# A change to a kernel

A Trainium2 kernel in Tile. Each change is traced through the code before it is run; then its result is given, and at the end why.

## The inputs

From the reference program:

~~~python
kernel_name = 'mk_adaln_d1_jaxref_r4_69b49a'
~~~

The reference program's inputs, by name, type and shape:

~~~text
L0_attn_out: float32 [4, 2048, 256]
L0_attn_Ww: float32 [256, 256]
L0_attn_Wr: float32 [256, 256]
L0_attn_decay: float32 [4]
L0_attn_log_alpha: float32 [4]
L0_ffn_w1_w: float32 [1024, 256]
L0_ffn_w1_s: float32 [1024]
L0_ffn_w2_w: float32 [1024, 256]
L0_ffn_w2_s: float32 [1024]
L0_ffn_h1_w: float32 [1024, 1024]
L0_ffn_h1_s: float32 [1024]
L0_ffn_h2_w: float32 [1024, 1024]
L0_ffn_h2_s: float32 [1024]
L0_ffn_w3_w: float32 [256, 1024]
L0_ffn_w3_s: float32 [256]
L0_c: float32 [4, 256]
L0_wmod: float32 [256, 1536]
~~~

## The kernel

This version passes the check below. Parts that the changes do not touch are left out, as marked.

~~~python
from contextlib import ExitStack, contextmanager
import numpy as np
import concourse.bass as bass
import concourse.tile as tile
from concourse import mybir
from concourse._compat import with_exitstack
F32 = mybir.dt.float32
FR = mybir.dt.float32r
BF = mybir.dt.bfloat16
U16 = mybir.dt.uint16
I32 = mybir.dt.int32
AF = mybir.ActivationFunctionType
ALU = mybir.AluOpType
AX = mybir.AxisListType
PSUM = bass.MemoryType.PSUM
DRAM = bass.MemoryType.DRAM
P = 128
C = 64
K = 32
IDENT = 0
KEPT = 128
DIFF, STRICT, PROW, TAIL = (KEPT + n for n in (0, 64, 128, 192))
NCONST = KEPT + 193
def constants():
    i = np.arange(P)
    t = (i % C)[:, None]
    col = np.arange(C)[None, :]
    out = np.zeros((P, NCONST), np.float32)
    out[:, IDENT:IDENT + P] = np.eye(P)
    out[:, DIFF:DIFF + C] = np.maximum(col - t, 0)
    out[:, STRICT:STRICT + C] = col > t
    out[:, PROW:PROW + C] = np.arange(C)
    out[:, TAIL] = C - 1 - i % C
    return out
def over(ap, dim, n):
    shape = list(ap.shape)
    shape.insert(dim, n)
    return ap.unsqueeze(dim).to_broadcast(shape)
class Engine:
    def __init__(self, eng):
        self.eng, self.last = eng, None
    def __getattr__(self, name):
        make = getattr(self.eng, name)
        def call(*args, **kwargs):
            made = make(*args, **kwargs)
            self.last = made.ins
            return made
        return call
@with_exitstack
def adaln_block_kernel(ctx: ExitStack, tc: tile.TileContext, x_in, ww, wr, decay, log_alpha, w1, w2, h1, h2, w3, scol,
                       s3, c_t, wmod, consts, out):
    nc = tc.nc
    B, T, D = x_in.shape
    H = decay.shape[0]
    HID = w1.shape[1]
    NK, NH = D // P, HID // P
    NS = T // C
    NP = NS // 2
    N = 2 * B * C
    EPS = 1e-5
    pe, dve, act, pool, sp = (Engine(e) for e in (nc.tensor, nc.vector, nc.scalar, nc.gpsimd, nc.sync))
    engines = (pe, dve, act, pool, sp)
    @contextmanager
    def stage():
        with ExitStack() as stack:
            for e in engines:
                if e.last is not None:
                    stack.enter_context(tc.issue_after(e.last))
            yield
    cp = ctx.enter_context(tc.tile_pool(name="const", bufs=1))
    ps2 = ctx.enter_context(tc.tile_pool(name="ps2", bufs=2, space=PSUM))
    ps1 = ctx.enter_context(tc.tile_pool(name="ps1", bufs=1, space=PSUM))
    pf = ctx.enter_context(tc.tile_pool(name="pf", bufs=3, space=PSUM))
    dp = ctx.enter_context(tc.tile_pool(name="dram", bufs=1, space=DRAM))
    kept = cp.tile([P, KEPT], F32, name="kept")
    ident = kept[:, IDENT:IDENT + P]
    wwT = cp.tile([P, NK, D], F32, name="wwT")
    wrT = cp.tile([P, 2, NK, D], F32, name="wrT")
    sc = cp.tile([P, 4, NH], F32, name="sc")
    LT = cp.tile([P, 4, C], F32, name="LT")
    NLT = cp.tile([P, 4, C], F32, name="NLT")
    gpT = cp.tile([P, 2, C], F32, name="gpT")
    gtail = cp.tile([P, H], F32, name="gtail")
    gC = cp.tile([P, 2], F32, name="gC")
    mod = cp.tile([P, 6, 2, D], F32, name="mod")
    half = cp.tile([P, 8], F32, name="half")
    SA, CA, GA, SB, CB, GB = range(6)
    fw1 = cp.tile([P, NK, HID], FR, name="fw1")
    fw2 = cp.tile([P, NK, HID], FR, name="fw2")
    fw3 = cp.tile([P, NH, D], FR, name="fw3")
    flag = cp.tile([1, 1], I32, name="flag")
    ys = [cp.tile([P, 2, D], F32, name=f"y{n}") for n in range(6)]
    rks = [cp.tile([P, 2, D], F32, name=f"rk{n}") for n in range(2)]
    keys = [cp.tile([P, 2, 2, 2, C + 1], F32, name=f"keys{n}") for n in range(2)]
    vs = [cp.tile([P, 2, D], F32, name=f"v{n}") for n in range(2)]
    rkgs = [cp.tile([P, 2, 2, 2, C], F32, name=f"rkg{n}") for n in range(2)]
    xn0 = rkgs[0].rearrange("q p n b t -> q (p n b t)").rearrange("q (n d) -> q n d", n=2)
    wkgs = [cp.tile([P, 2, D], F32, name=f"wkg{n}") for n in range(2)]
    hid = cp.tile([P, 2, D], F32, name="hid")
    IT = cp.tile([P, 2, 8, C], F32, name="IT")
    E = cp.tile([P, 2, 8, C], F32, name="E")
    S = cp.tile([P, 2, 4, C], F32, name="S")
    U = cp.tile([P, K, K], F32, name="U")
    Z = cp.tile([P, 16, K], F32, name="Z")
    Dm = cp.tile([P, 2, 8, K], F32, name="Dm")
    firsts = xn0, Dm.rearrange("q s u i -> q (s u i)").rearrange("q (n d) -> q n d", n=2)
    d1 = dp.tile([4, 2, 8, K, K], F32, name="d1")
    d2 = dp.tile([K, 4, 2, 8, K], F32, name="d2")
    fhs = [dp.tile([NH, P, NH, P], F32, name=f"fh{n}") for n in range(2)]
    dve.memset(half, -0.5)
    pool.memset(keys[0], 0.0)
    pool.memset(S, 0.0)
    pool.memset(wkgs[0], 0.0)
    ap = ctx.enter_context(tc.tile_pool(name="att", bufs=1))
    st = ctx.enter_context(tc.tile_pool(name="stats", bufs=2))
    def move(out, in_):
        sp.dma_start(out=out, in_=in_)
    def heads(t):
        return t.rearrange("q n (a d) -> q (n a) d", d=C)
    def load(s):
        for b in range(2):
            move(out=ys[s % 6][C * b:C * b + C], in_=x_in[b::2, s * C:(s + 1) * C, :].rearrange("q t d -> t q d"))
    def moments(s, tag="bs"):
        x = ys[s % 6]
        mv = st.tile([P, 2, 2], F32, tag="mv" + tag, name="mv", bufs=2)
        for n in range(2):
            bs = st.tile([P, 6], F32, tag="bs", name="bs")
            dve.bn_stats(bs, x[:, n, :])
            dve.bn_aggr(mv[:, n, :], bs)
        rs = st.tile([P, 2], F32, tag="rs" + tag, name="rs", bufs=2)
        dve.tensor_scalar(rs, mv[:, :, 1], EPS, None, ALU.add)
        pool.tensor_tensor(rs, rs, half[:, 0:2], ALU.pow)
        return mv, rs
    def modulated(to, s, got, shift, scale):
        x, (mv, rs) = ys[s % 6], got
        for n in range(2):
            dve.scalar_tensor_tensor(to[:, n, :], x[:, n, :], mv[:, n, 0:1], mod[:, scale, n, :], ALU.subtract, ALU.mult)
        for n in range(2):
            dve.scalar_tensor_tensor(to[:, n, :], to[:, n, :], rs[:, n:n + 1], mod[:, shift, n, :], ALU.mult, ALU.add)
    def local_hidden(s, hid, got):
        modulated(hid, s, got, SA, CA)
    def local_squares(hid):
        sq = ap.tile([P, 2, D], F32, tag="xn", name="sq")
        act.activation(sq, hid, AF.Square)
        return sq
    def local_sizes(sq):
        rn = st.tile([P, 8], F32, tag="rn", name="rn")
        dve.tensor_reduce(rn, heads(sq), AX.X, ALU.add)
        dve.tensor_scalar(rn, rn, 1e-24, None, ALU.max)
        pool.tensor_tensor(rn, rn, half, ALU.pow)
        return rn
    def local_units(s, hid, rn):
        pool.tensor_tensor(heads(rks[s % 2]), heads(hid), over(rn, 2, C), ALU.mult)
    def local_residual(s, hid):
        x = ys[s % 6]
        t = ap.tile([P, 2, D], F32, tag="tmp", name="gh")
        pool.tensor_tensor(t, hid, mod[:, GA], ALU.mult)
        pool.tensor_tensor(x, x, t, ALU.add)
    def local_keys(s, hid):
        key, rk = keys[s % 2], rks[s % 2]
        tp = ps2.tile([P, 2, 2, 2, P], F32, tag="a2", name="tp")
        for a, src in enumerate((hid, rk)):
            for p in range(2):
                for n in range(2):
                    pe.transpose(tp[:, a, p, n, :], src[:, n, p * P:(p + 1) * P], ident)
        k4, old = (t.rearrange("q p n b t -> q (p n b) t") for t in (key, keys[1 - s % 2]))
        if s > 0:
            act.copy(k4[:, :, 0:1], old[:, :, C:C + 1])
        act.copy(k4[:, :, 1:C + 1], tp[:, 1].rearrange("q p n (b t) -> q (p n b) t", t=C))
        hT = ap.tile([P, 2, 2, P], F32, tag="hT", name="hT")
        act.copy(hT[:, :, 0, :], tp[:, 0, :, 0, :])
        act.copy(hT[:, :, 1, :].rearrange("q p (b t) -> q p b t", t=C)[:, :, ::-1, :],
                 tp[:, 0, :, 1, :].rearrange("q p (b t) -> q p b t", t=C))
        return hT
    def local_reads(s):
        pool.tensor_tensor(rkgs[s % 2].rearrange("q p n b t -> q p (n b) t"),
                           keys[s % 2].rearrange("q p n b t -> q p (n b) t")[:, :, :, 1:C + 1], over(gpT, 2, 4), ALU.mult)
    def local_shift(s):
        rk, wkg = rks[s % 2], wkgs[s % 2]
        for b in range(2):
            if s > 0:
                move(out=wkg[C * b:C * b + 1], in_=rks[1 - s % 2][C * b + C - 1:C * b + C])
            move(out=wkg[C * b + 1:C * b + C], in_=rk[C * b:C * b + C - 1])
    def local_writes(s):
        w4 = wkgs[s % 2].rearrange("q n (a d) -> q n a d", d=C)
        pool.tensor_tensor(w4, w4, over(over(gtail, 1, 2), 3, C), ALU.mult)
    def local_values(s, hT):
        vp = ps1.tile([P, 2, D], F32, tag="a1", name="vp")
        for n in range(2):
            for k in range(NK):
                pe.matmul(vp[:, n, :], lhsT=hT[:, k, n, :], rhs=wwT[:, k, :], start=k == 0, stop=k == NK - 1)
        act.copy(vs[s % 2], vp)
    def local_grams(s, now=True):
        i, key = s % 2, keys[s % 2]
        G = ps2.tile([P, 2, 2, 256], F32, tag="a2", name="G")
# ... lines 196 to 203 left out
        def mask(m):
            to, at_, by = ((E, 0, NLT), (IT, 1, LT))[m]
            dve.tensor_tensor(to[:, i].rearrange("q (a n) t -> q a n t", n=2), g4[:, :, :, at_:at_ + C], over(by, 2, 2),
                              ALU.mult)
        if now:
            mask(0)
            mask(1)
        return mask
    def local_begin():
        for b in range(2):
            for k in range(2):
                r = slice(C * b + K * k, C * b + K * k + K)
                move(out=d1[2 * b + k].rearrange("s u j i -> j (s u) i"),
                     in_=E.rearrange("q s u i -> q (s u) i")[r, :, K * k:K * k + K])
        for g in range(2):
            move(out=U[C * g:C * g + C], in_=d1.rearrange("x s u j i -> (x s u) j i"))
        pool.memset(Z, 0.0)
        diag = Z.rearrange("q c i -> q (c i)")
        for g in range(2):
            pool.memset(diag[C * g:C * g + C, g::K + 2], 1.0)
    def local_inverse(j):
        n, w = j // 2 + 1, K - 1 - j
        t = ap.tile([P, 16, K], F32, tag="zt", name="zt")
        dve.tensor_tensor(t[:, 0:n, 0:w], Z[:, 0:n, j:j + 1].to_broadcast([P, n, w]), over(U[:, j, j + 1:K], 1, n),
                          ALU.mult)
        dve.tensor_tensor(Z[:, 0:n, j + 1:K], Z[:, 0:n, j + 1:K], t[:, 0:n, 0:w], ALU.add)
    def local_blocks():
        dst = d2.rearrange("(c g) x s u i -> g (x s u) c i", g=2)
        for g in range(2):
            move(out=dst[g], in_=Z[C * g:C * g + C])
        E4 = E.rearrange("q s (a n) i -> q (s a) n i", n=2)
        for b in range(2):
            for k in range(2):
                for n in range(2):
                    r = slice(C * (b ^ n) + K * k, C * (b ^ n) + K * k + K)
                    move(out=E4[r, :, n, K * k:K * k + K],
                         in_=d2[:, 2 * b + k].rearrange("j s (a n) i -> j (s a) n i", n=2)[:, :, n, :])
    def local_diagonal():
        E4, D4 = (t.rearrange("q s (a n) i -> q (s a) n i", n=2) for t in (E, Dm))
        dve.transpose(D4[:, :, 0, :], E4[:, :, 0, 0:K])
        for b in range(2):
            dve.transpose(D4[C * b:C * b + K, :, 1, :], E4[C * (1 - b):C * (1 - b) + K, :, 1, 0:K])
    def local_merge1():
        yp = ps2.tile([P, 2, 512], F32, tag="a2", name="yp")
        for i in range(2):
            for u in range(8):
                for b in range(2):
                    a, e, n, m = C * b, C * (b ^ u % 2), u % 2, (4 * i + u // 2) * K
                    pe.matmul(yp[e + K:e + C, n, m:m + K], lhsT=E[a:a + K, i, u, K:C], rhs=Dm[a:a + K, i, u, :],
                              start=True, stop=True)
        Y = ap.tile([P, 2, 8, K], F32, tag="zt", name="Y")
        for b in range(2):
            r = slice(C * b + K, C * b + C)
            act.copy(Y.rearrange("q s (a n) i -> q n (s a) i", n=2)[r],
                     yp[r, :, 0:8 * K].rearrange("q n (a i) -> q n a i", i=K))
        return Y
    def local_merge2(Y):
        ep = ps1.tile([P, 2, 8, K], F32, tag="a1", name="ep")
        for i in range(2):
            for u in range(8):
                for b in range(2):
                    a = C * b
                    pe.matmul(ep[a:a + K, i, u, :], lhsT=Y[a + K:a + C, i, u, :], rhs=E[a + K:a + C, i, u, K:C],
                              start=True, stop=True)
        for b in range(2):
            r = slice(C * b, C * b + K)
            act.copy(E[r, :, :, K:C], ep[r])
    UNITS = [(p, n, h, b) for p in range(2) for n in range(2) for h in range(2) for b in range(2)]
    BY_NH = [(p, n, h, b) for p in range(2) for b in range(2) for n in range(2) for h in range(2)]
    BY_NB = [(p, n, h, b) for p in range(2) for h in range(2) for n in range(2) for b in (1, 0)]
    def at(p, h):
        return slice(P * p + C * h, P * p + C * h + C)
    def rec_state(s):
        key, rkg, v = keys[s % 2], rkgs[s % 2], vs[s % 2]
        R = ps2.tile([P, 2, 512], F32, tag="a2", name="R")
        O = ps2.tile([P, 2, 512], F32, tag="a2", name="O")
        for p, n, h, b in UNITS:
            r, m = slice(C * h, C * h + C), (2 * n + p) * C
            e = C * (b ^ n)
            pe.matmul(R[e:e + C, h, m:m + C], lhsT=key[r, p, n, b, 0:C], rhs=S[r, b, 2 * p + n, :], start=True, stop=True)
        for p, n, h, b in BY_NH:
            r, o, m = slice(C * h, C * h + C), C * (h ^ n), (2 * p + b) * C
            pe.matmul(O[o:o + C, n, m:m + C], lhsT=S[r, b, 2 * p + n, :], rhs=rkg[r, p, n, b, :], start=True, stop=True)
        by = "q n (p h e) -> q h (n p) e"
        dve.tensor_tensor(v.rearrange(by, p=2, h=2), v.rearrange(by, p=2, h=2),
                          R[:, :, 0:256].rearrange("q h (m e) -> q h m e", e=C), ALU.subtract)
        oT = ap.tile([P, 4, 2, C], F32, tag="oT", name="oT", bufs=2)
        act.copy(oT.rearrange("q (p n) b t -> q n p (b t)", n=2), O[:, :, 0:256].rearrange("q n (p c) -> q n p c", p=2))
        return oT
    def rec_values(s):
        v = vs[s % 2]
        V = ps2.tile([P, 2, 512], F32, tag="a2", name="V")
        for p, n, h, b in BY_NB:
            q, e, u = slice(C * b, C * b + C), C * (b ^ n), 4 * h + 2 * p + n
            pe.matmul(V[q, n, at(p, h)], lhsT=E[e:e + C, s % 2, u, :], rhs=v[e:e + C, n, at(p, h)], start=True, stop=True)
        vn = ap.tile([P, 2, D], F32, tag="vn", name="vn")
        act.copy(vn, V[:, :, 0:D])
        return vn
    def rec_update(s, vn, oT):
        wkg = wkgs[s % 2]
        new = ps2.tile([P, 2, 2, 256], F32, tag="a2", name="new")
        OI, SS = new[:, :, 0, :], new[:, :, 1, :]
# ... lines 306 to 312 left out
        for p in range(2):
            m = slice(2 * p, 2 * p + 2)
            dve.scalar_tensor_tensor(S[:, :, m, :].rearrange("q b m e -> q b (m e)"),
                                     S[:, :, m, :].rearrange("q b m e -> q b (m e)"), gC[:, p:p + 1],
                                     SS[:, :, p * P:(p + 1) * P], ALU.mult, ALU.add)
        new4 = OI.rearrange("q b (m t) -> q m b t", t=C)
        if oT is None:
            oT = ap.tile([P, 4, 2, C], F32, tag="oT", name="oT", bufs=2)
# ... lines 321 to 324 left out
    def rec_out(s, oT):
        ap_ = ps1.tile([P, 2, D], F32, tag="a1", name="ap_")
        for n in range(2):
            for p in range(2):
                pe.matmul(ap_[:, n, :], lhsT=oT[:, 2 * p + n].rearrange("q b t -> q (b t)"), rhs=wrT[:, n, p, :],
                          start=p == 0, stop=p == 1)
        return ap_
    def rec_gain(s, ap_, eng=pool):
        y = ys[s % 6]
        t = ap.tile([P, 2, D], F32, tag="ga", name="ga")
        dve.tensor_tensor(t, ap_, mod[:, GA], ALU.mult)
        eng.tensor_tensor(y, y, t, ALU.add)
    def split(to, a, eng=None):
        act.copy(to[0], a)
        (eng or dve).tensor_tensor(to[1], a, to[0].bitcast(F32), ALU.subtract)
    def ffn_norm(s, got, xn=None):
        xn = ap.tile([P, 2, D], F32, tag="xn", name="xn") if xn is None else xn
        modulated(xn, s, got, SB, CB)
        return xn
    def ffn_turn(s, xn, hs, exact):
        tp = ps1.tile([P, NK, 2, P], F32, tag="a1", name="tpf")
        for k in range(NK):
            for n in range(2):
                pe.transpose(tp[:, k, n, :], xn[:, n, k * P:(k + 1) * P], ident)
        half_ = slice(s % 2 * B * C, (s % 2 + 1) * B * C)
        tp = tp.rearrange("q k n t -> q k (n t)")
        if exact:
            split([hs[:, :, 0, half_], hs[:, :, 1, half_]], tp)
        else:
            act.copy(hs[:, :, 0, half_], tp)
    class Ffn:
        GATED, GELU, LAST = 16, 64, 8
        UNITS = GATED + GELU + LAST
        def __init__(self, g, hs, fp, exact):
            self.g, self.a, self.fp, self.exact = g, hs, fp, exact
            self.parts = 2 if exact else 1
            self.next, self.new, self.coming, self.todo, self.lower, self.at = None, [], [], None, [], 0
        def run(self):
            for n, _ in enumerate(self.fractions()):
                while self.lower and self.lower[0][0] <= n:
                    self.lower.pop(0)[1]()
                self.at = n + 1
                yield
        def fractions(self):
            for o in range(NH):
                yield from self.gated(o)
            for layer in range(2):
                for o in range(NH):
                    yield from self.hidden(layer, o)
            yield from self.last()
        def cost(self, n):
            if n < self.GATED:
                got = (0.75, 0.7 if n == self.GATED - 1 else 0) if n % 2 else (0, 1.3)
            elif n < self.GATED + self.GELU:
                got = (0.75 if n % 4 == 1 else 0, 1.8 if n % 4 == 3 else 0)
            else:
                got = (0.75 if n == self.GATED + self.GELU + 1 or n >= self.UNITS - 3 and n % 2 else 0, 0)
            return 0.92, *got
        def boundary(self, n):
            left = -(n + 1 - self.GATED) % 32
            return 0.92 * left if n >= self.GATED - 4 and 0 < left < 4 else None
        def ring(self, k):
            return self.fp.tile([P, k, P], FR if self.exact else F32, tag="w", name="w", bufs=3)
        def fetch(self, src, o):
            t = self.ring(src.shape[0] // P)
            nc.sync.dma_start(out=t, in_=src[:, o:o + P].rearrange("(k p) o -> p k o", p=P))
            return t
        def acts(self, o):
            if o == 0:
                self.next = self.fp.tile([P, NH, self.parts, N], FR if self.exact else F32, tag="act", name="act")
            to = self.next[:, o, 0, :]
            if self.exact:
                to = self.fp.tile([P, N], F32, tag="raw", name="raw", bufs=4)
            return to
        def done(self, o, to, eng=dve, wait=0):
            if self.exact:
                high, low = (self.next[:, o, n, :] for n in range(2))
                act.copy(high, to)
                self.lower.append((self.at + wait, lambda: eng.tensor_tensor(low, to, high.bitcast(F32), ALU.subtract)))
            if o == NH - 1:
                self.a = self.next
        def product(self, ps, w, units):
            count = w.shape[1] * self.parts
            for m in range(count):
                k, i = divmod(m, self.parts)
                pe.matmul(ps, lhsT=w[:, k, :], rhs=self.a[:, k, i, :], start=m == 0, stop=m == count - 1)
                if (m + 1) * units % count == 0 and m < count - 1:
                    yield
        def gated(self, o):
            pair = []
            for w, src in ((fw1, w1), (fw2, w2)):
                ps = pf.tile([P, N], F32, tag="f", name="ps1")
                w = w[:, :, o * P:o * P + P] if self.exact else self.fetch(src, o * P)
                yield from self.product(ps, w, 1)
                pair.append(ps)
                if len(pair) == 1:
                    to = self.acts(o)
                    act.activation(to, ps, AF.Silu, scale=sc[:, 0, o:o + 1])
                    if self.todo:
                        self.done(*self.todo)
                    yield
            dve.scalar_tensor_tensor(to, pair[1], sc[:, 1, o:o + 1], to, ALU.mult, ALU.mult)
            self.todo = o, to, pool
            if o == NH - 1:
                self.done(o, to, wait=2)
# ... lines 430 to 432 left out
        def stream(self, m):
            if self.exact and m < 2 * NH:
                w = self.ring(NH)
                self.coming.append(w)
                act.dma_start(out=w.bitcast(F32), in_=fhs[m // NH][m % NH])
        def hidden(self, layer, o):
            ps = pf.tile([P, N], F32, tag="f", name="ps2")
            w = self.coming.pop(0) if self.exact else self.fetch((h1, h2)[layer], o * P)
            yield from self.product(ps, w, 4)
            to = self.acts(o)
            act.activation(to, ps, AF.Gelu, scale=sc[:, 2 + layer, o:o + 1])
            self.done(o, to, wait=2)
            self.stream(layer * NH + o + 3)
            yield
        def last(self):
            ps = [pf.tile([P, 2, D], F32, tag="f", name="ps3") for i in range(2)]
            most, count = (NH - 1) * self.parts, NH * self.parts
            def some(i, n, ms):
                at_ = slice((2 * i + n) * P, (2 * i + n + 1) * P)
                for d in (0,) if self.exact else range(0, D, P):
                    w = fw3 if self.exact else self.fetch(w3, d)
                    for m in ms if self.exact else range(count):
                        k, j = divmod(m, self.parts)
                        pe.matmul(ps[i][:, n, d:d + w.shape[2]], lhsT=self.a[:, k, j, at_], rhs=w[:, k, :],
                                  start=m == 0, stop=m == count - 1)
            for i in range(2):
                if self.exact:
                    some(i, 0, range(most))
                yield
                yield
            for i in range(2):
                some(i, 0, range(most, count))
                some(i, 1, range(count))
                t = ap.tile([P, 2, D], F32, tag="gb", name="gb")
                dve.tensor_tensor(t, ps[i], mod[:, GB], ALU.mult)
                self.new.append((2 * self.g + i, t))
                if self.g == NP - 1:
                    self.store(dve)
                yield
                yield
        def store(self, eng):
            s, t = self.new.pop(0)
            y = ys[s % 6]
            eng.tensor_tensor(y, y, t, ALU.add)
            for b in range(2):
                rows = out[b::2, s * C:(s + 1) * C, :].rearrange("q t d -> t q d")
                move(out=rows, in_=y[C * b:C * b + C])
    with tc.tile_pool(name="setup", bufs=1) as su:
        wmv = wmod.rearrange("(k p) o -> p k o", p=P)
        wm = [su.tile([P, NK, 2 * D], F32, name=f"wm{n}") for n in range(3)]
        act.dma_start(out=wm[0], in_=wmv[:, :, 0:2 * D])
        cT = su.tile([P, NK, B], F32, name="cT")
        move(out=cT, in_=c_t.rearrange("(k p) b -> p k b", p=P))
        dec = su.tile([P, 2, H], F32, name="dec")
        move(out=dec[:, 0, :], in_=decay.partition_broadcast(P))
        load(0)
        load(1)
        sk = su.tile([P, NCONST - KEPT], F32, name="sk")
        move(out=sk, in_=consts[:, KEPT:NCONST])
        move(out=kept, in_=consts[:, 0:KEPT])
        move(out=dec[:, 1, :], in_=log_alpha.partition_broadcast(P))
        load(2)
        move(out=wwT, in_=ww.rearrange("(k p) o -> p k o", p=P))
        parts = [(t, w, k) for t, w in ((fw1, w1), (fw2, w2)) for k in range(NK)]
        parts += [(fw3, w3, k) for k in range(0, NH, 4)] + [(fhs[n], w, k) for n, w in enumerate((h1, h2)) for k in range(NH)]
        staged, seen, known, gone = [], [], [], []
        def fetch(count):
            for n in range(count):
                t = su.tile([P, HID], F32, tag="st", name="st", bufs=14)
                _, w, k = parts[len(staged)]
                staged.append(t)
                k2 = HID // w.shape[1]
                act.dma_start(out=t.rearrange("q (k o) -> q k o", k=k2),
                              in_=w[P * k:P * (k + k2), :].rearrange("(k p) o -> p k o", p=P))
        bad = pf.tile([1, 512], F32, tag="f", name="bad")
        ones = su.tile([P, 1], BF, name="ones")
        dve.memset(ones, 1.0)
        def look(count):
            for n in range(len(seen), len(seen) + count):
                with stage():
                    low = su.tile([P, HID], BF, tag="low", name="low", bufs=3)
                    act.copy(low, staged[n].bitcast(U16).rearrange("q (o e) -> q o e", e=2)[:, :, 0])
                seen.append(low)
                if len(seen) - len(known) == 3:
                    counted()
        def counted():
            while len(known) < len(seen):
                n = len(known)
                known.append(n)
                with stage():
                    for m in range(2):
                        pe.matmul(bad, lhsT=ones, rhs=seen[n][:, 512 * m:512 * m + 512], start=n == 0 and m == 0,
                                  stop=n == len(parts) - 1 and m == 1)
        def keep(count):
            for n in range(count):
                at_ = 6 + len(gone)
                to, w, k = parts[at_]
                gone.append(at_)
                with stage():
                    act.dma_start(out=to[:, :, k, :].rearrange("o p c -> p o c"),
                                  in_=staged[at_].rearrange("q (o c) -> q o c", c=P))
        def part(at_, n):
            return sk[:, at_ - KEPT:at_ - KEPT + n]
        sg = su.tile([P, NK * B + H], F32, name="sg")
        gam = sg[:, NK * B:]
        act.activation(sg[:, 0:NK * B], cT.rearrange("q k b -> q (k b)"), AF.Sigmoid)
        act.activation(gam, dec[:, 0, :], AF.Sigmoid)
        scT = su.tile([P, NK, B], F32, name="scT")
        dve.tensor_tensor(scT.rearrange("q k b -> q (k b)"), cT.rearrange("q k b -> q (k b)"), sg[:, 0:NK * B], ALU.mult)
        scb = su.tile([P, NK, B, C], F32, name="scb")
        dve.tensor_copy(scb, over(scT, 3, C))
        with stage():
            fetch(12)
        lg = su.tile([P, H], F32, name="lg")
        with stage():
            act.activation(lg, gam, AF.Ln)
        def rows(n, k):
            return scb[:, k, 2 * n:2 * n + 2, :].rearrange("q b t -> q (b t)")
        def modulation(j):
            got = []
            for n in range(2):
                ps = pf.tile([P, 2, D], F32, tag="f", name="ps_mod")
                for k in range(NK):
                    pe.matmul(ps, lhsT=rows(n, k), rhs=wm[j][:, k, :], start=k == 0, stop=k == NK - 1)
                got.append(ps)
            return got
        with stage():
            got = [moments(0), moments(1)]
            for n, ps in enumerate(modulation(0)):
                dve.tensor_copy(mod[:, SA, n, :], ps[:, 0, :])
                dve.tensor_scalar(mod[:, CA, n, :], ps[:, 1, :], 1.0, None, ALU.add)
            lgc = su.tile([P, 2], F32, name="lgc")
            for h in range(2):
                r = slice(C * h, C * h + C)
                act.copy(lgc[r, :], lg[r, :].rearrange("q (p h) -> q h p", h=2)[:, h, :])
            for p in range(2):
                for h in range(2):
                    head = 2 * p + h
                    act.activation(LT[:, 2 * h + p, :], part(DIFF, C), AF.Exp, scale=lg[:, head:head + 1])
            act.activation(gtail, lg, AF.Exp, scale=part(TAIL, 1))
            for p in range(2):
                act.activation(gpT[:, p, :], part(PROW, C), AF.Exp, scale=lgc[:, p:p + 1])
            act.activation(gC, lgc, AF.Exp, scale=float(C))
        hids = [su.tile([P, 2, D], F32, name=f"hid{n}") for n in range(3)] + [hid]
        def begin(s, got):
            local_hidden(s, hids[s], got)
            sq = ap.tile([P, 2, D], F32, tag="xn", name="sq")
            dve.tensor_tensor(sq, hids[s], hids[s], ALU.mult)
            return local_sizes(sq)
        with stage():
            rn = begin(0, got[0])
            local_units(0, hids[0], rn)
        with stage():
            rn = begin(1, got[1])
            local_units(1, hids[1], rn)
            dve.tensor_tensor(LT, LT, over(part(STRICT, C), 1, 4), ALU.mult)
            dve.tensor_scalar(NLT, LT, -1.0, None, ALU.mult)
        look(2)
        with stage():
            hT0 = local_keys(0, hids[0])
        with stage():
            local_values(0, hT0)
        with stage():
            hT1 = local_keys(1, hids[1])
            masks = [local_grams(0, False), local_grams(1, False)]
        with stage():
            masks[0](0)
            masks[1](0)
        with stage():
            local_begin()
            local_shift(0)
            local_shift(1)
            masks[0](1)
            masks[1](1)
            got = moments(2)
        with stage():
            local_values(1, hT1)
        look(10)
        counted()
        with stage():
            rn = begin(2, got)
        with stage():
            for n in range(6):
                to, w, k = parts[n]
                k2 = HID // w.shape[1]
                dve.tensor_copy(to[:, k:k + k2, :].rearrange("q k o -> q (k o)"), staged[n])
            local_units(2, hids[2], rn)
        with stage():
            first = su.tile([K, K], F32, name="first")
            act.copy(first, U[P - K:P, 0, :])
            fetch(4)
            move(out=wm[1], in_=wmv[:, :, 2 * D:4 * D])
            move(out=wm[2], in_=wmv[:, :, 4 * D:6 * D])
            load(3)
            move(out=wrT[:, 0], in_=wr.rearrange("(k p) o -> p k o", p=P))
            for h in range(2):
                move(out=wrT[C * (1 - h):C * (1 - h) + C, 1], in_=wr.rearrange("(k h p) o -> h p k o", h=2, p=C)[h])
            s3b = su.tile([P, D], F32, name="s3b")
            move(out=s3b, in_=s3.partition_broadcast(P))
            move(out=sc, in_=scol)
        for j in range(K - 1):
            with stage():
                local_inverse(j)
        alc = su.tile([P, 2, 2], F32, name="alc")
        with stage():
            for h in range(2):
                r = slice(C * h, C * h + C)
                for n in range(2):
                    act.copy(alc[r, n, :], dec[r, 1, :].rearrange("q (p h) -> q h p", h=2)[:, h ^ n, :])
            act.activation(alc, alc, AF.Exp)
        with stage():
            for n, ps in enumerate(modulation(1)):
                act.copy(mod[:, GA, n, :], ps[:, 0, :])
                act.copy(mod[:, SB, n, :], ps[:, 1, :])
        keep(6)
        with stage():
            hT = local_keys(2, hids[2])
        with stage():
            for n, ps in enumerate(modulation(2)):
                act.activation(mod[:, CB, n, :], ps[:, 0, :], AF.Identity, bias=1.0)
                act.copy(mod[:, GB, n, :], ps[:, 1, :])
        look(4)
        counted()
        def bounded(to):
            ab = su.tile([P, D], F32, tag="size", name="size", bufs=2)
            dve.scalar_tensor_tensor(ab, to, -1.0, to, ALU.mult, ALU.max)
            dve.tensor_scalar(ab, ab, 0.25, None, ALU.max)
            dve.tensor_scalar(to, to, 0.0, 2.0, ALU.is_ge, ALU.mult)
            dve.scalar_tensor_tensor(to, to, -1.0, ab, ALU.add, ALU.mult)
        with stage():
            local_blocks()
            pool.tensor_copy(first[:, 0:1], Z[0:K, K // 2 - 1, K - 1:K])
        with stage():
            for n in range(2):
                bounded(mod[:, GA, n, :])
            local_writes(0)
            local_writes(1)
            local_reads(1)
        with stage():
            for n in range(2):
                bounded(mod[:, GB, n, :])
            dve.tensor_tensor(mod[:, GB], mod[:, GB], over(s3b, 1, 2), ALU.mult)
            local_residual(0, hids[0])
        with stage():
            got = moments(3)
            for p in range(2):
                for n in range(2):
                    dve.tensor_scalar(wrT[:, n, p, :], wrT[:, n, p, :], alc[:, n, p:p + 1], None, ALU.mult)
        with stage():
            local_diagonal()
            act.copy(first[:, 0:1], Dm[0:K, 1, 7, K - 1:K])
            fetch(6)
        keep(2)
        with stage():
            Y = local_merge1()
            local_residual(1, hids[1])
        with stage():
            local_merge2(Y)
        with stage():
            vn = rec_values(0)
            rn = begin(3, got)
        with stage():
            oT = rec_update(0, vn, None)
            local_shift(2)
            local_units(3, hid, rn)
            local_residual(2, hids[2])
        look(2)
        with stage():
            oT1 = rec_state(1)
        with stage():
            vn = rec_values(1)
        with stage():
            a = rec_out(0, oT)
        look(1)
        with stage():
            rec_gain(0, a, dve)
        with stage():
            oT = rec_update(1, vn, oT1)
        with stage():
            got = moments(0)
            a = rec_out(1, oT)
            local_shift(3)
        look(1)
        with stage():
            local_values(2, hT)
        with stage():
            hT = local_keys(3, hid)
        with stage():
            masks = [local_grams(2, False), local_grams(3, False)]
            ffn_norm(0, got, firsts[0])
        with stage():
            rec_gain(1, a, dve)
        look(2)
        counted()
        some = su.tile([1, 1], F32, name="some")
        with stage():
            got = moments(1)
        with stage():
            for m in range(2):
                masks[0](m)
        with stage():
            ffn_norm(1, got, firsts[1])
        with stage():
            dve.tensor_reduce(some, bad, AX.X, ALU.add)
            dve.tensor_scalar(flag, some, 0.0, None, ALU.is_gt)
        with stage():
            for m in range(2):
                masks[1](m)
            local_begin()
            local_values(3, hT)
            for k in range(NH):
                move(out=fhs[1][:, :, k, :], in_=h2[k * P:(k + 1) * P, :].rearrange("p (o c) -> o p c", c=P))
    val = nc.values_load(flag, min_val=0, max_val=1)
    COSTS = {"state": (1.05, 0.75, 0.6, (("a2", 2.6), ("a2", 2.6))), "merge1": (0.5, 0, 1.2, (("a2", 2.4),)),
             "merge2": (0.6, 0, 1.2, (("a1", 2.4),)), "V": (0.5, 0, 0.6, (("a2", 1.8),)),
             "update": (1.05, 1.7, 0, (("a2", 3.2),)), "out": (1.55, 0, 0, (("a1", 9.0),)), "gain": (0, 0.75, 0, ()),
             "fmom": (0, 1.3, 0, ()), "norm": (0, 2.0, 0, ()), "turn": (0.45, 0.75, 0.6, (("a1", 2.6),)),
             "mom": (0, 1.3, 0, ()), "hidden": (0, 2.0, 0, ()), "squares": (0, 0, 0.65, ()), "sizes": (0, 0.9, 0, ()),
             "keys": (0.85, 0, 1.7, (("a2", 2.9),)), "values": (1.55, 0, 0.6, (("a1", 2.5),)),
             "gram": (0.6, 1.4, 0, (("a2", 2.7),)), "row": (0, 0.55, 0, ()), "diag": (0, 1.3, 0, ())}
    class Beside:
        RANK = ("diag", "merge1", "merge2", "V", "update", "state1", "gram", "begin", "blocks", "keys", "gain", "out", "fmom",
                "norm", "turn", "units1", "row", "state0", "units0", "sizes", "squares", "shift", "reads", "values",
                "writes", "residual", "hidden", "mom", "load")
        SHARED = {"squares": "sizes", "norm": "turn"}
        APART = ("row", "mom", "hidden", "sizes")
        def __init__(self, exact, fp, done):
            self.exact, self.fp, self.hs, self.had = exact, fp, None, {}
            self.t, self.dve, self.act, self.limit, self.gated, self.taken, self.ahead = 0.0, 0.0, 0.0, None, False, False, False
            self.free = {"a1": [0.0], "a2": [0.0, 0.0]}
            self.done = dict.fromkeys(done, -20.0) | {("begin", 1): -2.0}
            self.todo = []
            for g in range(NP):
                self.pair(g)
            self.todo.sort(key=lambda e: self.RANK.index(f"{e[0][0]}{e[0][1] % 2}" if e[0][0] in ("state", "units") else e[0][0]))
        def add(self, kind, s, what, args, after, to=None):
            if (kind, s) not in self.done:
                self.todo.append(((kind, s), what, args, after, to))
        def step(self, s):
            oT = f"oT{s % 2}"
            self.add("state", s, rec_state, (s,), [("update", s - 1, 2.8), ("out", s - 2, 0), ("reads", s, 2.5)], oT)
            self.add("V", s, rec_values, (s,), [("merge2", s // 2, 4.2), ("state", s, 3.6), ("values", s, 3.5)], "vn")
            self.add("update", s, rec_update, (s, "vn", oT), [("V", s, 2.2), ("writes", s, 2.0)], oT)
            self.add("out", s, rec_out, (s, oT), [("update", s, 4.0), ("gain", s - 1, 0)], "ap")
            self.add("gain", s, rec_gain, (s, "ap"), [("out", s, 1.9), ("residual", s, 3.5)])
            self.add("fmom", s, lambda s: moments(s, "f"), (s,), [("gain", s, 3.0), ("norm", s - 2, 0)], f"fmv{s % 2}")
            self.add("norm", s, ffn_norm, (s, f"fmv{s % 2}"), [("fmom", s, 2.8), ("turn", s - 1, 0)], "xn")
            self.add("turn", s, self.turn, (s, "xn"), [("norm", s, 2.6)] + ([("gated", s // 2 - 1, 0)] if s > 1 else []))
        def local(self, s):
            g = s // 2
            self.add("load", s, load, (s,), [("store", s - 6, 0)] if s > 5 else [])
            self.add("mom", s, moments, (s,), [("load", s, 6.0), ("hidden", s - 1, 0)], "mv")
            self.add("hidden", s, local_hidden, (s, hid, "mv"),
                     [("mom", s, 2.8), ("keys", s - 1, 0), ("residual", s - 1, 1.5)])
            self.add("squares", s, local_squares, (hid,), [("hidden", s, 2.4), ("sizes", s - 1, 0)], "sq")
            self.add("sizes", s, local_sizes, ("sq",), [("squares", s, 1.2)], "rn")
            self.add("units", s, local_units, (s, hid, "rn"), [("sizes", s, 1.5), ("shift", s - 1, 0), ("keys", s - 2, 0)])
            self.add("residual", s, local_residual, (s, hid), [("units", s, 0)])
            self.add("keys", s, local_keys, (s, hid), [("units", s, 4.0), ("values", s - 1, 0), ("gram", s - 2, 0),
                                                       ("state", s - 2, 0), ("reads", s - 2, 0)], "hT")
            self.add("reads", s, local_reads, (s,), [("keys", s, 2.0), ("state", s - 2, 0)])
            self.add("values", s, local_values, (s, "hT"), [("keys", s, 2.4), ("V", s - 2, 0)])
            self.add("shift", s, local_shift, (s,), [("units", s, 3.0), ("update", s - 2, 0)])
            self.add("writes", s, local_writes, (s,), [("shift", s, 4.5)])
            self.add("gram", s, local_grams, (s,), [("keys", s, 2.8), ("V", g * 2 - 1, 0), ("update", g * 2 - 1, 0)])
        def pair(self, g):
            a, b = 2 * g, 2 * g + 1
            if g > 0:
                self.add("diag", g, local_diagonal, (), [("blocks", g, 10.0)])
                self.add("merge1", g, local_merge1, (), [("diag", g, 2.2)], "Y")
                self.add("merge2", g, local_merge2, ("Y",), [("merge1", g, 3.2)])
            self.step(a)
            self.step(b)
# ... lines 806 to 812 left out
        def turn(self, s, xn):
            if s % 2 == 0:
                self.hs = self.fp.tile([P, NK, 2 if self.exact else 1, N], FR if self.exact else F32, tag="hs",
                                       name="hs", bufs=1)
            ffn_turn(s, xn, self.hs, self.exact)
        def ready(self, key, after):
# ... lines 819 to 835 left out
        def hinders(self, n, soon):
            key = self.todo[n][0]
            kept = self.t, self.dve, self.act, {k: list(v) for k, v in self.free.items()}
            self.takes(key)
            self.t = kept[0]
            late = any(m < n and kept[0] < r < kept[0] + 4 and self.todo[m][0][0] not in self.APART
                       and (self.ready(self.todo[m][0], self.todo[m][3]) or 0) > r + 0.1 for r, m in soon)
            self.t, self.dve, self.act, self.free = kept
            return late
        def takes(self, key):
            on_pe, on_dve, on_act, tiles = COSTS.get(key[0], (0, 0, 0, ()))
            start = self.t
            self.passed(on_pe, on_dve, on_act)
            for k, time in tiles:
                self.free[k].sort()
                self.free[k][0] = max(start + time, self.dve + 0.3 if on_dve else 0, self.act + 0.3 if on_act else 0)
            if key[0] == "gain":
                self.free["a1"] = [self.dve + 0.3]
        def issue(self, e):
            key, what, args, _, to = e
            self.todo.remove(e)
            with stage():
                got = what(*(self.had[a] if isinstance(a, str) else a for a in args))
            if to:
                self.had[to] = got
            if key[0] in self.SHARED:
                self.taken = True
# ... lines 863 to 866 left out
        def run(self, until=None):
            while True:
                soon = [(r, n) for n, e in enumerate(self.todo) if (r := self.ready(e[0], e[3])) is not None]
                now = next((n for r, n in soon if r <= self.t and not self.hinders(n, soon)), None)
                if now is not None:
                    self.issue(self.todo[now])
                elif until and until not in self.done:
                    self.t = max(self.t + 0.2, min(soon)[0])
                else:
                    return
        def passed(self, on_pe, on_dve, on_act):
            self.t += on_pe
            if on_dve:
                self.dve = max(self.dve, self.t) + on_dve
            if on_act:
                self.act = max(self.act, self.t) + on_act
    SET_UP = [(kind, s) for s in range(4) for kind in (
# ... lines 884 to 888 left out
    def steps(exact):
        for e in engines:
            e.last = None
        with tc.tile_pool(name="ffn", bufs=2) as fp:
            beside = Beside(exact, fp, SET_UP)
            for s in range(2):
                with stage():
                    beside.turn(s, firsts[s])
            f = None
            for g in range(NP):
# ... lines 899 to 902 left out
                while True:
# ... lines 904 to 910 left out
                    if before and n == Ffn.GATED + 1:
                        with stage():
                            before.store(pool)
                        beside.done["store", 2 * g - 1] = beside.t
                    if g < NP - 1 and n == Ffn.UNITS - 3:
                        with stage():
                            f.store(pool)
                        beside.done["store", 2 * g] = beside.t
                    if n == Ffn.GATED - 1:
# ... lines 920 to 927 left out
def kernel(**inputs):
# ... lines 929 to 941 left out
    for name, a in given.items():
        a = np.ascontiguousarray(a)
        arrays[f"in_{name}_dram"] = a
        args.append(nc.dram_tensor(f"in_{name}_dram", a.shape, mybir.dt.from_np(a.dtype), kind="ExternalInput").ap())
    shape = g["L0_attn_out"].shape
    args.append(nc.dram_tensor("out_0_dram", shape, F32, kind="ExternalOutput").ap())
# ... lines 948 to 952 left out
~~~

## The check

Each version is built for the chip and then run in the instruction-level simulator with its race detector on. The run must end, and the outputs must be finite and agree with the reference within bounds. A version can fail by a data race, a semaphore race, a deadlock, NaN or inf, wrong values, a read of memory that it has not written, or a refusal by the build. The simulator fills memory that was never written with NaN and refuses most reads of bytes that still belong to an earlier tile. Tile gives a tile its slot at its first write; tiles of one tag take their slots in the order in which the code first writes them, while other ready work may be reordered; a deadlock over slots is found when the kernel is built.

## Change 1, to the kernel above

~~~diff
--- before.py
+++ after.py
@@ -498,7 +498,7 @@
         staged, seen, known, gone = [], [], [], []
         def fetch(count):
             for n in range(count):
-                t = su.tile([P, HID], F32, tag="st", name="st", bufs=14)
+                t = su.tile([P, HID], F32, tag="st", name="st", bufs=12)
                 _, w, k = parts[len(staged)]
                 staged.append(t)
                 k2 = HID // w.shape[1]
@@ -506,15 +506,12 @@
                               in_=w[P * k:P * (k + k2), :].rearrange("(k p) o -> p k o", p=P))
         bad = pf.tile([1, 512], F32, tag="f", name="bad")
         ones = su.tile([P, 1], BF, name="ones")
-        dve.memset(ones, 1.0)
         def look(count):
             for n in range(len(seen), len(seen) + count):
                 with stage():
-                    low = su.tile([P, HID], BF, tag="low", name="low", bufs=3)
+                    low = su.tile([P, HID], BF, tag="low", name="low", bufs=9)
                     act.copy(low, staged[n].bitcast(U16).rearrange("q (o e) -> q o e", e=2)[:, :, 0])
                 seen.append(low)
-                if len(seen) - len(known) == 3:
-                    counted()
         def counted():
             while len(known) < len(seen):
                 n = len(known)
@@ -542,7 +539,7 @@
         scb = su.tile([P, NK, B, C], F32, name="scb")
         dve.tensor_copy(scb, over(scT, 3, C))
         with stage():
-            fetch(12)
+            fetch(8)
         lg = su.tile([P, H], F32, name="lg")
         with stage():
             act.activation(lg, gam, AF.Ln)
@@ -587,7 +584,6 @@
             local_units(1, hids[1], rn)
             dve.tensor_tensor(LT, LT, over(part(STRICT, C), 1, 4), ALU.mult)
             dve.tensor_scalar(NLT, LT, -1.0, None, ALU.mult)
-        look(2)
         with stage():
             hT0 = local_keys(0, hids[0])
         with stage():
@@ -607,8 +603,7 @@
             got = moments(2)
         with stage():
             local_values(1, hT1)
-        look(10)
-        counted()
+        look(6)
         with stage():
             rn = begin(2, got)
         with stage():
@@ -644,15 +639,14 @@
             for n, ps in enumerate(modulation(1)):
                 act.copy(mod[:, GA, n, :], ps[:, 0, :])
                 act.copy(mod[:, SB, n, :], ps[:, 1, :])
-        keep(6)
+        keep(4)
         with stage():
             hT = local_keys(2, hids[2])
         with stage():
             for n, ps in enumerate(modulation(2)):
                 act.activation(mod[:, CB, n, :], ps[:, 0, :], AF.Identity, bias=1.0)
                 act.copy(mod[:, GB, n, :], ps[:, 1, :])
-        look(4)
-        counted()
+        look(3)
         def bounded(to):
             ab = su.tile([P, D], F32, tag="size", name="size", bufs=2)
             dve.scalar_tensor_tensor(ab, to, -1.0, to, ALU.mult, ALU.max)
@@ -662,6 +656,8 @@
         with stage():
             local_blocks()
             pool.tensor_copy(first[:, 0:1], Z[0:K, K // 2 - 1, K - 1:K])
+            pool.memset(ones, 1.0)
+        counted()
         with stage():
             for n in range(2):
                 bounded(mod[:, GA, n, :])
@@ -669,9 +665,14 @@
             local_writes(1)
             local_reads(1)
         with stage():
-            for n in range(2):
-                bounded(mod[:, GB, n, :])
-            dve.tensor_tensor(mod[:, GB], mod[:, GB], over(s3b, 1, 2), ALU.mult)
+            local_diagonal()
+            act.copy(first[:, 0:1], Dm[0:K, 1, 7, K - 1:K])
+            fetch(4)
+        keep(2)
+        with stage():
+            fetch(2)
+        with stage():
+            Y = local_merge1()
             local_residual(0, hids[0])
         with stage():
             got = moments(3)
@@ -679,15 +680,8 @@
                 for n in range(2):
                     dve.tensor_scalar(wrT[:, n, p, :], wrT[:, n, p, :], alc[:, n, p:p + 1], None, ALU.mult)
         with stage():
-            local_diagonal()
-            act.copy(first[:, 0:1], Dm[0:K, 1, 7, K - 1:K])
-            fetch(6)
-        keep(2)
-        with stage():
-            Y = local_merge1()
+            local_merge2(Y)
             local_residual(1, hids[1])
-        with stage():
-            local_merge2(Y)
         with stage():
             vn = rec_values(0)
             rn = begin(3, got)
@@ -696,14 +690,20 @@
             local_shift(2)
             local_units(3, hid, rn)
             local_residual(2, hids[2])
+        look(1)
+        with stage():
+            fetch(4)
+        with stage():
+            oT1 = rec_state(1)
+        with stage():
+            vn = rec_values(1)
         look(2)
         with stage():
-            oT1 = rec_state(1)
-        with stage():
-            vn = rec_values(1)
+            for n in range(2):
+                bounded(mod[:, GB, n, :])
+            dve.tensor_tensor(mod[:, GB], mod[:, GB], over(s3b, 1, 2), ALU.mult)
         with stage():
             a = rec_out(0, oT)
-        look(1)
         with stage():
             rec_gain(0, a, dve)
         with stage():
@@ -712,7 +712,7 @@
             got = moments(0)
             a = rec_out(1, oT)
             local_shift(3)
-        look(1)
+        look(2)
         with stage():
             local_values(2, hT)
         with stage():
@@ -722,16 +722,20 @@
             ffn_norm(0, got, firsts[0])
         with stage():
             rec_gain(1, a, dve)
+        look(4)
+        counted()
+        some = su.tile([1, 1], F32, name="some")
+        with stage():
+            got = moments(1)
         look(2)
         counted()
-        some = su.tile([1, 1], F32, name="some")
-        with stage():
-            got = moments(1)
+        with stage():
+            ffn_norm(1, got, firsts[1])
+        look(22 - len(seen))
+        counted()
         with stage():
             for m in range(2):
                 masks[0](m)
-        with stage():
-            ffn_norm(1, got, firsts[1])
         with stage():
             dve.tensor_reduce(some, bad, AX.X, ALU.add)
             dve.tensor_scalar(flag, some, 0.0, None, ALU.is_gt)
~~~

### Trace

1. The diff, hunk by hunk.
- `st` goes from 14 to 12 slots of [128, HID] F32.
- `dve.memset(ones, 1.0)` goes; `low` goes from 3 to 9 BF slots; the automatic `counted()` at three goes.
- The first `fetch(12)` becomes `fetch(8)`.
- `look(2)` goes; `look(10)` plus `counted()` becomes `look(6)`.
- `keep(6)` becomes `keep(4)`; `look(4)` plus `counted()` becomes `look(3)`.
- `pool.memset(ones, 1.0)` and `counted()` follow `local_blocks`.
- The stage of `local_diagonal` moves up, with `fetch(4)`, `keep(2)`, `fetch(2)` in place of `fetch(6)` and `keep(2)`. Merges and residuals shift.
- `bounded(mod[:, GB])` moves after `rec_values(1)`; `fetch(4)` is added after `look(1)`.
- The tail gets `look(2)`, `look(4)`, `look(2)`, `look(22 - len(seen))` with counts between; `masks[0]` moves behind `ffn_norm(1, ...)`.

2. Sizes. `GATED = 16` is two units per output block, so NH = 8 and HID = 1024. The transposes pair with D = 256, so NK = 2. `x_in[b::2]` fills two rows per half, so B = 4. `parts` holds fw1 at 0–1, fw2 at 2–3, fw3 at 4–5 (k = 0, 4), `fhs[0]` at 6–13 and `fhs[1]` at 14–21, which is 22 entries.

3. Does every part get fetched? Now 8 + 4 + 4 + 2 + 4 = 22; before 12 + 4 + 6 = 22. Parts 0–21 are all staged.

4. Are the 12 `st` slots released in time? Tiles 0–11 take them freely. Tiles 12–15 need 0–3 released: `look(6)` reads those on ScalarE and the `for n in range(6)` loop of `dve.tensor_copy` reads them on VectorE, both issued earlier. Tiles 16–17 need 4–5, same readers. Tiles 18–21 need 6–9: `look(3)` reads 6–8, `look(1)` reads 9, and `keep(4)` copies 6–9 out, all before the last `fetch(4)`. No reader of an old tile stands behind the write that waits for it, so no slot cycle.

5. Are the 9 `low` slots enough? `look(6)` and `look(3)` give nine, then `counted()` consumes 0–8. Then 1 + 2 + 2 + 4 = 9 more (9–17), counted again. Then two (18–19), counted, and `22 - 20 = 2` (20–21), counted. At most nine are uncounted at a time. The first matmul has `start=n == 0 and m == 0` and the last has `n == 21 and m == 1`; every part is looked at before the reduction reads `bad`.

6. Who writes `ones` before its first read? `pool.memset(ones, 1.0)` is written in the code ahead of `counted()`, and the matmul reads `ones` as lhsT, so Tile orders it. GpSimd writes an SBUF BF tile, not PSUM, and the memset waits only for the preceding Pool copy out of `Z`. Closed by that line.

7. PSUM `bad` in tag "f" with three slots: its first write now comes after `modulation(2)`, whose tiles are evacuated by the `act` copies written before. `bad` holds one slot, leaving nothing else in "f" waiting during setup. Closed.

8. Space, bytes per partition. `st` loses 8192, `low` gains 12288, a net +4096. Constants: 99648 (fw1/fw2/fw3 24576, mod 12288, ys 12288, the rest 50496). Working tags xn, tmp, hT, zt, vn, ga, gb at 2048 and oT at 4096: 18432. Statistics: about 384. Setup: wm 12288, st 49152, low 18432, hids 6144, scb 2048, size 2048, s3b 1024, sk 800, small ones about 448, giving 92384. The sum is 210848, against the about 208 KiB that the Trainium skill's SBUF page gives as usable. It fits by about 2 KiB.

9. Does the reordering break data? `bounded(mod[:, GA])` stays ahead of `local_residual(0)`. GB has no reader until the FFN, and `s3b` was loaded earlier. `local_diagonal` follows `local_blocks`, and its E reads depend on those DMAs. `firsts[1]` aliases `Dm`; `ffn_norm(1, ...)` overwrites it after `local_merge1` read it. Delaying `masks[0]` keeps both G tiles in the two a2 slots, but between stand only moments, norm and `counted()`, which use no a2. Tile tracks these pairs. Nothing found here.

10. Does every part reach its destination? Parts 0–5 go to fw1, fw2, fw3 by the VectorE loop. `fhs[1]` is written by eight `move` calls from `h2`. `fhs[0]` has one writer, `keep`, with `at_ = 6 + len(gone)`. Old calls: `keep(6)` for 6–11 and `keep(2)` for 12–13, that is k = 0–7. New calls: `keep(4)` for 6, 7, 8, 9 (k = 0–3), and `keep(2)` for 10, 11 (k = 4, 5). The old `keep(2)` is removed in the diff and one is added, so no third call exists. Parts 12 and 13 are staged, looked at and counted, but never copied. `fhs[0][:, :, 6:8, :]` has no writer.

11. Who reads those bytes? `stream` does `act.dma_start(out=w.bitcast(F32), in_=fhs[m // NH][m % NH])`. For m = 0 that is all of `fhs[0][0]`, [128, 8, 128], including k = 6 and 7; the same holds for m = 1–7. `hidden(0, o)` then multiplies by `w[:, k, :]` for every k from 0 to 7. A quarter of each block is unwritten DRAM, which the simulator holds as NaN. No ordering can supply it.

12. Is that path taken? `stream` acts only if `self.exact`; the other path fetches from `h1` directly. The line choosing between them from `val` is left out (steps, partly left out). The flag says whether any weight has nonzero low 16 bits, and the exact path keeps weights in one FR part, which suits weights whose low halves are zero. Whether the drawn weights are so is not printed; that is the remaining doubt.

13. Weighing. Slots, counts, space and reorderings close. The missing copy of parts 12 and 13 is certain on every schedule of the exact branch, and its first sign is the weight DMA reading never-written DRAM; NaN in the GELU layer's sums would follow from it. The forecast is a read of unwritten memory, with NaN as the nearest alternative label, and a pass only if the other branch runs.

Verdict before the run: it reads memory that it has not written, or goes out of bounds (chance of passing: 10 in 100).

### Result

The version produced NaN or inf.

~~~text
NonfiniteError: fh0_109 has 32768 nan elements, 25%
~~~

## Trying a fix

Steps 10 and 11 hold, and the run settles the doubt of step 12. The 32768 nan of `fh0_109` are 128 × 2 × 128 elements, 25% of one block of 128 × 8 × 128: the two k-slices of parts 12 and 13. `keep` has to cover eight parts.

~~~diff
--- before.py
+++ after.py
@@ -669,5 +669,5 @@
             act.copy(first[:, 0:1], Dm[0:K, 1, 7, K - 1:K])
             fetch(4)
-        keep(2)
+        keep(4)
         with stage():
             fetch(2)
~~~

`keep(4)` followed by `keep(4)` now copies parts 6 to 13 into k = 0 to 7 of `fhs[0]`. Parts 12 and 13 are staged by the `fetch(4)` just before, into slots whose readers stand earlier, so no slot cycle appears. No tile is added, and parts 12 and 13 are never displaced in the 12 slots. The ScalarE queue gains two waits. The remaining risk is a fault in the main loop that the NaN stopped the run from reaching. Chance of passing: 92 in 100.

The patched version passed the check.

The run confirms that `fhs[0]` is now complete; it stayed in the simulator and was not repeated on a chip. The patch cures the fault and adds only the two missing copies. Both are issued right behind the `fetch(4)` that loads parts 12 and 13, so their waits stand before the ScalarE copies of `local_merge1`. A separate `keep(2)` later in the setup would also complete the set.

## Why change 1 failed

Every k of `fhs[0]` needs its own copy by `keep`; the rule comes from the code, where `at_ = 6 + len(gone)` advances only by those calls and `fhs[0]` has no other printed writer. Before the change `keep(6)` and `keep(2)` made eight. On the chip the same code would have `hidden` multiply by two k-blocks of whatever lay in that DRAM, giving wrong values unless it happened to hold the right weights (not run).

The trace in hindsight. The forecast was right about the cause, but step 13 ranked a refused read of unwritten memory first and NaN as the alternative; the checker reported the NaN itself. Steps 10 and 11 decided it: the first counted the `keep` calls, the second found the reader and the quarter. In step 6 the wait of the `memset` on the copy out of `Z` is not forced by the printed code, since `stage` orders both only behind earlier Pool work. Step 9's list of what stands between omits `look` and `rec_gain`, which use no a2 either. Step 12 left open whether the exact branch runs; the message on `fh0` shows that it does, since `stream` is the only printed reader of `fhs[0]`. No second fault was named, and the patched version's pass supports the closures of steps 4 to 9 on slots, space and order in the simulator.

To carry over. When a change splits or resizes staged `fetch`, `look` and `keep` calls, total each kind separately against the parts it must cover, since a part can be fetched and counted yet never copied to its destination.
